# A change to a kernel

A Trainium2 kernel in raw Bass. Each change is traced through the code before it is run; then its result is given, and at the end why.

## The inputs

From the reference program:

~~~python
kernel_name = 'mk_adj_ffn_d1_adj_r2_6849b8'
~~~

The reference program's inputs, by name, type and shape:

~~~text
x: float32 [8, 1024, 128]
adj: int32 [1024, 1024]
L0_gnn_W: float32 [128, 128]
L0_gnn_a: float32 [256, 1]
L0_ffn_Wq_pk: float32 [128, 1024]
L0_ffn_pk_keys: float32 [2, 128, 8, 64]
L0_ffn_Wq: float32 [128, 1024]
L0_ffn_keys_table: float32 [131072, 128]
L0_ffn_values_table: float32 [131072, 128]
L0_ffn_Wo: float32 [1024, 128]
~~~

## The kernel

This version passes the check below.

~~~python
from contextlib import ExitStack
import concourse.bass as bass
from concourse import mybir
ALU = mybir.AluOpType
ACT = mybir.ActivationFunctionType
F32 = mybir.dt.float32
BF16 = mybir.dt.bfloat16
I32 = mybir.dt.int32
U32 = mybir.dt.uint32
AX_X = mybir.AxisListType.X
P = 128
BATCH = 8
N = 1024
TILES = N // P
HEADS = 8
DK = 64
TOPK = 16
NUM_KV = P * P
KV = 2 * P
RING = 4
UNITS = TILES
PE_ROWS = 8
EPS = 1e-5
ALPHA = 0.2
LEAD = 2
SUMMED = UNITS - LEAD
BIG = 1e30
TAKEN = -3e38
STAIRS = [(0, 1, 16), (1, 1, 8), (2, 2, 5), (4, 4, 3), (8, 8, 1)]
CAND = sum(i * j for _, i, j in STAIRS)
def gat_and_product_key_attention(nc, x, adj, W, WT, a, WqpkT, keysT, Wq, table, Wo, out):
    with ExitStack() as ctx:
        def sb(name, shape, dt=F32):
            return ctx.enter_context(nc.sbuf_tensor(name, shape, dt))
        def bank(name, shape):
            return ctx.enter_context(nc.psum_tensor(name, shape, F32))
        def sem(name):
            return ctx.enter_context(nc.semaphore(name))
        ident = sb("ident", [P, P])
        causal = sb("causal", [P, P])
        rank_u = sb("rank_u", [P, CAND, TOPK], U32)
        rank = sb("rank", [P, CAND, TOPK], BF16)
        head_row = sb("head_row", [P, HEADS])
        mask = sb("mask", [P, TILES, N])
        w_ext = sb("w_ext", [P, P + 1])
        w_t = sb("w_t", [P, P])
        a_sb = sb("a_sb", [P, 2])
        a_ext = sb("a_ext", [P, P + 1])
        w_dst = sb("w_dst", [P, P])
        pk = sb("pk", [P, HEADS, 2, P])
        wq = sb("wq", [P, HEADS, P])
        wo = sb("wo", [P, HEADS, P])
        wq_cur = sb("wq_cur", [P, P])
        xin = sb("xin", [P, TILES, P])
        hn = sb("hn", [P, N])
        hnT = sb("hnT", [P, N])
        wh = sb("wh", [P, TILES, P + 1])
        dst = sb("dst", [P, N])
        edge = sb("edge", [P, N])
        row = sb("row", [P, 16])
        stat = sb("stat", [P, TILES, 6])
        mv = sb("mv", [P, TILES, 2])
        rstd = sb("rstd", [P, TILES])
        hp = sb("hp", [P, P])
        hneg = sb("hneg", [P, P])
        x1 = sb("x1", [P, P])
        xn = sb("xn", [P, P])
        gstat = sb("gstat", [P, 6])
        gmv = sb("gmv", [P, 2])
        acc = sb("acc", [P, 2, TILES * P])
        xnT = sb("xnT", [P, 2, TILES * P])
        xt = sb("xt", [P, 2, P])
        side = sb("side", [P, 2, 2, TOPK])
        sidx = sb("sidx", [P, 2, TOPK], U32)
        left = sb("left", [P, 2, P])
        cand = sb("cand", [P, 2, CAND])
        cleft = sb("cleft", [P, CAND])
        top = sb("top", [P, TOPK])
        ntop = sb("ntop", [P, 1])
        pos = sb("pos", [P, TOPK], U32)
        posb = sb("posb", [P, TOPK], BF16)
        is_at = sb("is_at", [P, CAND, TOPK], BF16)
        hot = sb("hot", [P, CAND, TOPK])
        ew = sb("ew", [P, TOPK])
        ewsum = sb("ewsum", [P, 2])
        wgt = sb("wgt", [P, UNITS, TOPK])
        idx = sb("idx", [P, UNITS, TOPK], U32)
        ring = sb("ring", [P, RING, TOPK, KV])
        part = sb("part", [P, KV])
        kv = sb("kv", [P, TILES, KV])
        diag = sb("diag", [P, PE_ROWS, P])
        kT = sb("kT", [P, TILES * P])
        qT = sb("qT", [P, TILES * P])
        prob = sb("prob", [P, N])
        probT = sb("probT", [P, N])
        oT = sb("oT", [P, P])
        nmax = sb("nmax", [P, 1])
        psum_row = sb("psum_row", [P, 1])
        rz = sb("rz", [P, 1])
        R_MAX, R_M0, R_NM, R_SUM, R_RECIP, R_STD, R_RSTD = range(7)
        ps_v = bank("ps_v", [P, 2, KV])
        ps_t = bank("ps_t", [P, 3, P])
        ps_w = bank("ps_w", [P, 4 * P])
        ps_s = bank("ps_s", [P, N])
        ps_p = bank("ps_p", [P, 2, 4 * P])
        ps_o = bank("ps_o", [P, 2, P])
        pw_ps = ps_w[:, 0:KV]
        wh_ps = ps_w[:, KV:KV + P + 1]
        ps_sim = ps_v[:, 0, :]
        ps_part = ps_v[:, 1, :]
        oT_ps = ps_o[:, 0, :]
        y_ps = ps_o[:, 1, :]
        w_dma = sem("w_dma")
        in_dma = sem("in_dma")
        adj_dma = sem("adj_dma")
        x_dma = sem("x_dma")
        out_dma = sem("out_dma")
        rows_dma = [sem(f"rows_dma{t}") for t in range(UNITS)]
        consts = sem("consts")
        dve_step = sem("dve_step")
        a_ready = sem("a_ready")
        masked = sem("masked")
        pk_mm = sem("pk_mm")
        pk_copied = sem("pk_copied")
        aux_mm = sem("aux_mm")
        aux_copied = sem("aux_copied")
        hvar = sem("hvar")
        hstd = sem("hstd")
        hn_ready = sem("hn_ready")
        hn_tp = sem("hn_tp")
        hnT_copied = sem("hnT_copied")
        wh_mm = sem("wh_mm")
        wh_copied = sem("wh_copied")
        dst_mm = sem("dst_mm")
        dst_copied = sem("dst_copied")
        g_edge = sem("g_edge")
        g_exp = sem("g_exp")
        g_tp = sem("g_tp")
        g_tp_copied = sem("g_tp_copied")
        g_mm = sem("g_mm")
        g_neg = sem("g_neg")
        g_elu = sem("g_elu")
        g_var = sem("g_var")
        g_std = sem("g_std")
        g_xn = sem("g_xn")
        g_xnT = sem("g_xnT")
        g_xnT_copied = sem("g_xnT_copied")
        xt_copied = sem("xt_copied")
        sim_mm = sem("sim_mm")
        sim_read = sem("sim_read")
        wq_copied = sem("wq_copied")
        q_mm = sem("q_mm")
        q_copied = sem("q_copied")
        top_ready = sem("top_ready")
        exp_top = sem("exp_top")
        idx_ready = sem("idx_ready")
        rows_summed = sem("rows_summed")
        diag_ready = sem("diag_ready")
        pw_mm = sem("pw_mm")
        k_tp = sem("k_tp")
        k_copied = sem("k_copied")
        s_mm = sem("s_mm")
        max_ready = sem("max_ready")
        p_exp = sem("p_exp")
        p_tp = sem("p_tp")
        p_copied = sem("p_copied")
        o_mm = sem("o_mm")
        o_copied = sem("o_copied")
        y_mm = sem("y_mm")
        y_added = sem("y_added")
        sp_mark = sem("sp_mark")
        pool_mark = sem("pool_mark")
        act_mark = sem("act_mark")
        dve_mark = sem("dve_mark")
        HALVES = [1 + (t >= 4) for t in range(TILES)]
        HALVES_ALL = sum(HALVES)
        def halves(n, t):
            return n * HALVES_ALL + sum(HALVES[:t])
        wpk_t = ring[0:DK, 0, :, :].rearrange("p a b -> p (a b)")[:, 0:2 * HEADS * P] \
            .rearrange("p (m n) -> p m n", n=P)
        keys_t = ring[0:DK, 1, :, :].rearrange("p a b -> p (a b)")[:, 0:2 * HEADS * P] \
            .rearrange("p (m n) -> p m n", n=P)
        block = ctx.enter_context(nc.Block())
        @block.sync
        def _(sp):
            sp.dma_start(xin[:], x[0].rearrange("(t p) d -> p t d", p=P)).then_inc(x_dma, 16)
            sp.dma_start(w_t[:], WT).then_inc(w_dma, 16)
            sp.dma_start(a_sb[:], a).then_inc(w_dma, 16)
            sp.dma_start(w_ext[:, 0:P], W).then_inc(w_dma, 16)
            sp.dma_start(mask[:].bitcast(I32), adj.rearrange("(t p) n -> p t n", p=P)).then_inc(adj_dma, 16)
            sp.dma_start(wpk_t, WqpkT).then_inc(in_dma, 16)
            sp.dma_start(keys_t, keysT).then_inc(in_dma, 16)
            sp.dma_start(wq[:], Wq.rearrange("p (h n) -> p h n", h=HEADS)).then_inc(in_dma, 16)
            sp.dma_start(wo[:], Wo.rearrange("(h p) n -> p h n", p=P)).then_inc(in_dma, 16)
            def stores(b):
                for t in range(TILES):
                    sp.wait_ge(y_added, b * HEADS * UNITS + (HEADS - 1) * UNITS + t + 1)
                    sp.sem_inc(sp_mark, 1)
                    src = acc[:, bass.ds(b % 2, 1), t * P:(t + 1) * P].rearrange("p o n -> p (o n)")
                    dst_ = out[bass.ds(b, 1), t * P:(t + 1) * P, :].rearrange("o p n -> (o p) n")
                    sp.dma_start(dst_, src).then_inc(out_dma, 16)
            def load(b):
                sp.wait_ge(g_xn, b * TILES)
                sp.sem_inc(sp_mark, 1)
                sp.dma_start(xin[:], x[bass.ds(b, 1)].rearrange("o (t p) d -> (o p) t d", p=P)) \
                    .then_inc(x_dma, 16)
            load(1)
            with sp.Fori(2, BATCH) as b:
                load(b)
                stores(b - 2)
            stores(BATCH - 2)
            stores(BATCH - 1)
            sp.wait_ge(out_dma, BATCH * TILES * 16)
        @block.gpsimd
        def _(pool):
            nc.gpsimd.memset(ident[:], 0.0).then_inc(consts, 1)
            nc.gpsimd.memset(causal[:], 0.0).then_inc(consts, 1)
            nc.gpsimd.iota(rank_u[:], pattern=[[1, CAND], [0, TOPK]], base=0, channel_multiplier=0).then_inc(consts, 1)
            for h in range(HEADS):
                nc.gpsimd.memset(head_row[:, h:h + 1], float(h * NUM_KV)).then_inc(consts, 1)
            pool.wait_ge(consts, 3 + HEADS)
            nc.gpsimd.affine_select(out=ident[:], in_=ident[:], compare_op=ALU.not_equal, fill=1.0,
                                    base=0, pattern=[[-1, P]], channel_multiplier=1).then_inc(consts, 1)
            nc.gpsimd.affine_select(out=causal[:], in_=causal[:], compare_op=ALU.is_ge, fill=-BIG,
                                    base=0, pattern=[[-1, P]], channel_multiplier=1).then_inc(consts, 1)
            def gathers(t):
                for k in range(TOPK):
                    pool.indirect_dma_start(
                        out=ring[:, t % RING, k, :], out_offset=None, in_=table,
                        in_offset=bass.IndirectOffsetOnAxis(ap=idx[:, t, k:k + 1], axis=0),
                        bounds_check=HEADS * NUM_KV - 1, oob_is_err=True).then_inc(rows_dma[t], 16)
            for t in range(UNITS):
                pool.wait_ge(idx_ready, t + 1)
                if t == 0:
                    pool.wait_ge(pk_mm, 4)
                if t >= RING:
                    pool.wait_ge(rows_summed, t - RING + 1)
                gathers(t)
            with pool.Fori(1, BATCH * HEADS) as n:
                for t in range(UNITS):
                    pool.wait_ge(idx_ready, n * UNITS + t + 1)
                    pool.wait_ge(rows_summed, n * UNITS + t - RING + 1)
                    pool.sem_inc(pool_mark, 1)
                    gathers(t)
        @block.scalar
        def _(act):
            def projection(bn):
                act.wait_ge(hvar, bn + 1)
                nc.scalar.activation(rstd[:], mv[:, :, 1], ACT.Sqrt).then_inc(hstd, 1)
                for c in range(2):
                    act.wait_ge(hn_tp, 2 * bn + c + 1)
                    nc.scalar.copy(hnT[:, c * 512:(c + 1) * 512], ps_p[:, c, :]).then_inc(hnT_copied, 1)
                for t in range(TILES):
                    act.wait_ge(wh_mm, TILES * bn + t + 1)
                    nc.scalar.copy(wh[:, t, :], ps_p[:, t % 2, 0:P + 1]).then_inc(wh_copied, 1)
                for c in range(2):
                    act.wait_ge(dst_mm, 2 * bn + c + 1)
                    nc.scalar.copy(dst[:, c * 512:(c + 1) * 512], ps_p[:, c, :]).then_inc(dst_copied, 1)
            def graph_exp(g):
                act.wait_ge(g_edge, g + 1)
                nc.scalar.activation(hn[:], edge[:], ACT.Exp, bias=row[:, R_NM:R_NM + 1],
                                     accum_out=row[:, R_SUM:R_SUM + 1]).then_inc(g_exp, 1)
            def graph_copy(g):
                for c in range(2):
                    act.wait_ge(g_tp, 2 * g + c + 1)
                    nc.scalar.copy(hnT[:, c * 512:(c + 1) * 512], ps_p[:, c, :]).then_inc(g_tp_copied, 1)
            def graph_elu(g):
                act.wait_ge(g_neg, g + 1)
                nc.scalar.activation(hneg[:], hneg[:], ACT.Exp).then_inc(g_elu, 1)
            def graph_sqrt(g):
                act.wait_ge(g_var, g + 1)
                nc.scalar.activation(row[:, R_STD:R_STD + 1], row[:, R_STD:R_STD + 1], ACT.Sqrt).then_inc(g_std, 1)
            def graph_keep(bn, it, g):
                act.wait_ge(g_xnT, g + 1)
                act.sem_inc(act_mark, 1)
                nc.scalar.copy(xnT[:, bass.ds(bn % 2, 1), bass.ds(it * P, P)].rearrange("p o n -> p (o n)"),
                               ps_t[:, 1, :]).then_inc(g_xnT_copied, 1)
            def choose_begin(b, a_unit, t):
                if not isinstance(a_unit, int) or a_unit >= 2:
                    act.wait_ge(q_mm, a_unit - 1)
                act.wait_ge(g_xnT_copied, b * TILES + t + 1)
                act.sem_inc(act_mark, 1)
                nc.scalar.copy(xt[:, t % 2, :],
                               xnT[:, bass.ds(b % 2, 1), t * P:(t + 1) * P].rearrange("p o n -> p (o n)")) \
                    .then_inc(xt_copied, 1)
            def choose_query(a_unit, t):
                act.wait_ge(q_mm, a_unit + 1)
                nc.scalar.mul(qT[:, t * P:(t + 1) * P], ps_t[:, 2, :], float(P) ** -0.5).then_inc(q_copied, 1)
            def choose_softmax(a_unit):
                act.wait_ge(top_ready, a_unit + 1)
                nc.scalar.activation(ew[:], top[:], ACT.Exp, bias=ntop[:, 0:1],
                                     accum_out=ewsum[:, 0:1]).then_inc(exp_top, 1)
            def query_weights(h, heads_done):
                act.wait_ge(q_mm, heads_done * UNITS)
                act.sem_inc(act_mark, 1)
                nc.scalar.copy(wq_cur[:], wq[:, bass.ds(h, 1), :].rearrange("p o n -> p (o n)")) \
                    .then_inc(wq_copied, 1)
            def diagonals(n, t):
                act.wait_ge(pw_mm, n * UNITS + t)
                act.wait_ge(idx_ready, n * UNITS + t + 1)
                for k in range(PE_ROWS):
                    nc.scalar.mul(diag[:, k, :], ident[:], wgt[:, t, k:k + 1]).then_inc(diag_ready, 1)
            def attend_begin(n, t):
                act.wait_ge(k_tp, n * UNITS + t + 1)
                nc.scalar.copy(kT[:, t * P:(t + 1) * P], ps_t[:, 0, :]).then_inc(k_copied, 1)
            def attend(n, t):
                cols = (t + 1) * P
                act.wait_ge(max_ready, n * UNITS + t + 1)
                nc.scalar.activation(prob[:, 0:cols], ps_s[:, 0:cols], ACT.Exp, bias=nmax[:, 0:1],
                                     accum_out=psum_row[:, 0:1]).then_inc(p_exp, 1)
                for c in range(HALVES[t]):
                    m = min(512, cols - 512 * c)
                    act.wait_ge(p_tp, halves(n, t) + c + 1)
                    nc.scalar.copy(probT[:, c * 512:c * 512 + m], ps_p[:, c, 0:m]).then_inc(p_copied, 1)
                act.wait_ge(o_mm, n * UNITS + t + 1)
                nc.scalar.copy(oT[:], oT_ps).then_inc(o_copied, 1)
            act.wait_ge(aux_mm, 1)
            nc.scalar.copy(w_ext[:, P:P + 1], wh_ps[:, 0:1]).then_inc(aux_copied, 1)
            nc.scalar.copy(w_dst[:], wh_ps[:, 1:P + 1]).then_inc(aux_copied, 1)
            projection(0)
            for g in range(4):
                act.wait_ge(pk_mm, g + 1)
                nc.scalar.copy(pk[:].rearrange("p h s n -> p (h s n)")[:, g * 512:(g + 1) * 512],
                               ps_s[:, g % 2 * 512:(g % 2 + 1) * 512]).then_inc(pk_copied, 1)
            act.wait_ge(in_dma, 4 * 16)
            nc.scalar.copy(wq_cur[:], wq[:, 0, :]).then_inc(wq_copied, 1)
            graph_exp(0)
            graph_copy(0)
            for it in range(TILES):
                if it >= LEAD:
                    diagonals(0, it - LEAD)
                graph_elu(it)
                graph_sqrt(it)
                graph_keep(0, it, it)
                choose_begin(0, it, it)
                choose_query(it, it)
                if it < TILES - 1:
                    graph_exp(it + 1)
                    graph_copy(it + 1)
                choose_softmax(it)
            choose_begin(0, UNITS, 0)
            diagonals(0, SUMMED)
            query_weights(1, 1)
            def head(b, h, n, graph, ahead, first=False):
                if ahead and not first:
                    query_weights((h + 1) % HEADS, n + 1)
                for t in range(UNITS):
                    if graph:
                        g = n + TILES
                        if t == 1:
                            graph_exp(g)
                        if t == 2:
                            graph_copy(g)
                        if t == 4:
                            graph_elu(g)
                        if t == 5:
                            graph_sqrt(g)
                        if t == 6:
                            graph_keep(b + 1, h, g)
                    if t:
                        attend(n, t - 1)
                    elif not first:
                        attend(n - 1, UNITS - 1)
                    if ahead:
                        t1 = (t + 1) % UNITS
                        n1 = n + 1 + (t + 1) // UNITS
                        choose_begin(n1 // HEADS if graph else BATCH - 1, n1 * UNITS + t1, t1)
                        choose_softmax((n + 1) * UNITS + t)
                    attend_begin(n, t)
                    if t < UNITS - 1:
                        if not first or t + 1 > SUMMED:
                            diagonals(n, t + 1)
                    elif ahead:
                        diagonals(n + 1, 0)
                    if ahead:
                        choose_query((n + 1) * UNITS + t, t)
                if not ahead:
                    attend(n, UNITS - 1)
            projection(1)
            head(0, 0, 0, True, True, True)
            with act.Fori(1, HEADS) as h:
                head(0, h, h, True, True)
            with act.Fori(1, BATCH - 1) as b:
                projection(b + 1)
                with act.Fori(0, HEADS) as h:
                    head(b, h, b * HEADS + h, True, True)
            last = BATCH - 1
            with act.Fori(0, HEADS - 1) as h:
                head(last, h, last * HEADS + h, False, True)
            head(last, HEADS - 1, BATCH * HEADS - 1, False, False)
        @block.tensor
        def _(pe):
            def projection(bn):
                if not isinstance(bn, int):
                    pe.wait_ge(p_copied, halves((bn - 1) * HEADS, 0) - HALVES[-1])
                elif bn:
                    pe.wait_ge(g_tp_copied, 2 * TILES)
                for c in range(2):
                    pe.wait_ge(hn_ready, TILES * bn + 4 * c + 4)
                    for j in range(4):
                        t = 4 * c + j
                        ins = nc.tensor.transpose(ps_p[:, c, j * P:(j + 1) * P], hn[:, t * P:(t + 1) * P], ident[:])
                    ins.then_inc(hn_tp, 1)
                pe.wait_ge(hnT_copied, 2 * bn + 2)
                if isinstance(bn, int) and bn == 0:
                    pe.wait_ge(aux_copied, 2)
                for t in range(TILES):
                    if t >= 2:
                        pe.wait_ge(wh_copied, TILES * bn + t - 1)
                    nc.tensor.matmul(ps_p[:, t % 2, 0:P + 1], hnT[:, t * P:(t + 1) * P], w_ext[:],
                                     start=True, stop=True).then_inc(wh_mm, 1)
                pe.wait_ge(wh_copied, TILES * (bn + 1))
                for c in range(2):
                    nc.tensor.matmul(ps_p[:, c, :], w_dst[:], hnT[:, c * 512:(c + 1) * 512],
                                     start=True, stop=True).then_inc(dst_mm, 1)
            def graph_transposes(g):
                pe.wait_ge(g_exp, g + 1)
                for c in range(2):
                    for j in range(4):
                        t = 4 * c + j
                        ins = nc.tensor.transpose(ps_p[:, c, j * P:(j + 1) * P], hn[:, t * P:(t + 1) * P], ident[:])
                    ins.then_inc(g_tp, 1)
            def graph_sum(bn, g, place):
                pe.wait_ge(wh_copied, TILES * (bn + 1))
                pe.wait_ge(g_neg, g)
                pe.wait_ge(g_tp_copied, 2 * g + 2)
                for j in range(TILES):
                    ins = nc.tensor.matmul(place[:, 0:P], hnT[:, j * P:(j + 1) * P], wh[:, j, 0:P],
                                           start=(j == 0), stop=(j == TILES - 1))
                ins.then_inc(g_mm, 1)
            def graph_turn(g, queries):
                pe.wait_ge(g_xn, g + 1)
                pe.wait_ge(g_xnT_copied, g)
                pe.wait_ge(q_copied, queries)
                nc.tensor.transpose(ps_t[:, 1, :], xn[:], ident[:]).then_inc(g_xnT, 1)
            def similarities(h, a_unit, t):
                pe.wait_ge(xt_copied, a_unit + 1)
                pe.wait_ge(sim_read, a_unit)
                if isinstance(a_unit, int) and a_unit == 0:
                    pe.wait_ge(pk_copied, 4)
                nc.tensor.matmul(ps_sim, xt[:, t % 2, :],
                                 pk[:, bass.ds(h, 1), :, :].rearrange("p o s n -> p (o s n)"),
                                 start=True, stop=True).then_inc(sim_mm, 1)
            def query(a_unit, t):
                pe.wait_ge(q_copied, a_unit)
                pe.wait_ge(wq_copied, heads_made[0])
                nc.tensor.matmul(ps_t[:, 2, :], wq_cur[:], xt[:, t % 2, :], start=True, stop=True) \
                    .then_inc(q_mm, 1)
            heads_made = [1]
            def weigh(n, t, graph):
                u = n * UNITS + t
                pe.wait_ge(rows_dma[t], (n + 1) * TOPK * 16)
                pe.wait_ge(diag_ready, (u + 1) * PE_ROWS)
                pe.wait_ge(rows_summed, u)
                if t == 4 and graph:
                    pe.wait_ge(g_neg, n + TILES + 1)
                for k in range(PE_ROWS):
                    ins = nc.tensor.matmul(pw_ps, diag[:, k, :], ring[:, t % RING, k, :],
                                           start=(k == 0), stop=(k == PE_ROWS - 1))
                ins.then_inc(pw_mm, 1)
            def turn_keys(n, t):
                u = n * UNITS + t
                pe.wait_ge(rows_summed, u + 1)
                pe.wait_ge(q_copied, min((n + 1) * UNITS + t, BATCH * HEADS * UNITS) if isinstance(n, int)
                           else (n + 1) * UNITS + t)
                if t == 6:
                    pe.wait_ge(g_xnT_copied, graph_rows[0])
                nc.tensor.transpose(ps_t[:, 0, :], kv[:, t, 0:P], ident[:]).then_inc(k_tp, 1)
            def scores(n, t):
                u = n * UNITS + t
                if isinstance(n, int) and u == 0:
                    pe.wait_ge(g_neg, TILES)
                pe.wait_ge(k_copied, u + 1)
                pe.wait_ge(p_exp, u)
                q = qT[:, t * P:(t + 1) * P]
                cols = (t + 1) * P
                for c in range(HALVES[t]):
                    m = min(512, cols - 512 * c)
                    nc.tensor.matmul(ps_s[:, c * 512:c * 512 + m], q, kT[:, c * 512:c * 512 + m],
                                     start=True, stop=(c < HALVES[t] - 1))
                nc.tensor.matmul(ps_s[:, t * P:cols], ident[:], causal[:], start=False, stop=True) \
                    .then_inc(s_mm, 1)
            batch_made = [1]
            def attend(h, n, t, graph):
                u = n * UNITS + t
                first_unit = isinstance(u, int) and u == 0
                pe.wait_ge(p_exp, u + 1)
                pe.wait_ge(p_copied, halves(n, t))
                if t == 1 and graph:
                    pe.wait_ge(g_tp_copied, graph_rows[0] * 2)
                if t == UNITS - 1 or first_unit:
                    pe.wait_ge(dst_copied, batch_made[0] * 2)
                for c in range(HALVES[t]):
                    for j in range(4 * c, min(4 * c + 4, t + 1)):
                        ins = nc.tensor.transpose(ps_p[:, c, (j % 4) * P:(j % 4 + 1) * P],
                                                  prob[:, j * P:(j + 1) * P], ident[:])
                    ins.then_inc(p_tp, 1)
                pe.wait_ge(y_added, u)
                pe.wait_ge(p_copied, halves(n, t) + HALVES[t])
                for j in range(t + 1):
                    ins = nc.tensor.matmul(oT_ps, kv[:, j, P:KV], probT[:, j * P:(j + 1) * P],
                                           start=(j == 0), stop=(j == t))
                ins.then_inc(o_mm, 1)
                pe.wait_ge(o_copied, u + 1)
                nc.tensor.matmul(y_ps, oT[:], wo[:, bass.ds(h, 1), :].rearrange("p o n -> p (o n)"),
                                 start=True, stop=True).then_inc(y_mm, 1)
            graph_rows = [None]
            pe.wait_ge(w_dma, 3 * 16)
            pe.wait_ge(a_ready, 2)
            nc.tensor.matmul(wh_ps, w_t[:], a_ext[:], start=True, stop=True).then_inc(aux_mm, 1)
            pe.wait_ge(consts, 5 + HEADS)
            projection(0)
            pe.wait_ge(in_dma, 4 * 16)
            for g in range(4):
                if g >= 2:
                    pe.wait_ge(pk_copied, g - 1)
                for j in range(4):
                    m = 4 * g + j
                    ins = nc.tensor.matmul(ps_s[:, (4 * (g % 2) + j) * P:(4 * (g % 2) + j + 1) * P],
                                           wpk_t[:, m, :], keys_t[:, m, :], start=True, stop=True)
                ins.then_inc(pk_mm, 1)
            pe.wait_ge(dst_copied, 2)
            graph_transposes(0)
            graph_sum(0, 0, ps_s)
            for it in range(TILES):
                graph_turn(it, it)
                similarities(0, it, it)
                query(it, it)
                if it >= LEAD:
                    weigh(0, it - LEAD, False)
                if it < TILES - 1:
                    graph_transposes(it + 1)
                    graph_sum(0, it + 1, ps_s)
            pe.wait_ge(rows_summed, SUMMED)
            similarities(1, UNITS, 0)
            def head(b, h, n, graph, ahead, first=False):
                heads_made[0] = n + 2
                batch_made[0] = b + 2 if graph else BATCH
                graph_rows[0] = n + TILES + 1 if graph else BATCH * TILES
                for t in range(UNITS):
                    if graph and t == 3:
                        pe.wait_ge(rows_summed, n * UNITS + t)
                        graph_sum(b + 1, n + TILES, wh_ps)
                    if not first or t >= SUMMED:
                        weigh(n, t, graph)
                    if graph:
                        if t == 2:
                            pe.wait_ge(p_copied, halves(n, 1))
                            graph_transposes(n + TILES)
                        if t == 6:
                            graph_turn(n + TILES, (n + 1) * UNITS + t)
                    if t:
                        attend(h, n, t - 1, graph)
                    elif not first:
                        attend((h + HEADS - 1) % HEADS, n - 1, UNITS - 1, graph)
                    turn_keys(n, t)
                    if ahead:
                        t1 = (t + 1) % UNITS
                        n1 = n + 1 + (t + 1) // UNITS
                        similarities(n1 % HEADS, n1 * UNITS + t1, t1)
                    scores(n, t)
                    if ahead:
                        query((n + 1) * UNITS + t, t)
                if not ahead:
                    attend(h, n, UNITS - 1, graph)
            projection(1)
            head(0, 0, 0, True, True, True)
            with pe.Fori(1, HEADS) as h:
                head(0, h, h, True, True)
            with pe.Fori(1, BATCH - 1) as b:
                projection(b + 1)
                with pe.Fori(0, HEADS) as h:
                    head(b, h, b * HEADS + h, True, True)
            last = BATCH - 1
            with pe.Fori(0, HEADS - 1) as h:
                head(last, h, last * HEADS + h, False, True)
            head(last, HEADS - 1, BATCH * HEADS - 1, False, False)
        @block.vector
        def _(dve):
            steps = [0]
            def step(ins):
                steps[0] += 1
                ins.then_inc(dve_step, 1)
                return steps[0]
            def after(count):
                dve.wait_ge(dve_step, count)
            def clear_steps():
                after(steps[0])
                dve.sem_clear(dve_step)
                steps[0] = 0
            def projection(bn):
                dve.wait_ge(x_dma, 16 * (bn + 1))
                for t in range(TILES):
                    c = step(nc.vector.bn_stats(stat[:, t, :], xin[:, t, :]))
                after(c)
                for t in range(TILES):
                    c = step(nc.vector.bn_aggr(mv[:, t, :], stat[:, t, :]))
                after(c)
                nc.vector.tensor_scalar(mv[:, :, 1], mv[:, :, 1], EPS, None, ALU.add).then_inc(hvar, 1)
                dve.wait_ge(hstd, bn + 1)
                c = step(nc.vector.reciprocal(rstd[:], rstd[:]))
                after(c)
                dve.wait_ge(g_mm, TILES * bn)
                for t in range(TILES):
                    nc.vector.tensor_scalar(hn[:, t * P:(t + 1) * P], xin[:, t, :], mv[:, t, 0:1],
                                            rstd[:, t:t + 1], ALU.subtract, ALU.mult).then_inc(hn_ready, 1)
            def graph_edges(bn, it, g):
                src = wh[:, bass.ds(it, 1), P:P + 1].rearrange("p o n -> p (o n)")
                m = mask[:, bass.ds(it, 1), :].rearrange("p o n -> p (o n)")
                dve.wait_ge(dst_copied, 2 * bn + 2)
                dve.wait_ge(g_exp, g)
                c = step(nc.vector.tensor_tensor(edge[:], dst[:], m, ALU.add))
                after(c)
                c = step(nc.vector.tensor_reduce(row[:, R_MAX:R_MAX + 1], edge[:], AX_X, ALU.max))
                c = step(nc.vector.tensor_scalar(edge[:], edge[:], src, None, ALU.add))
                after(c)
                c1 = step(nc.vector.tensor_scalar(row[:, R_M0:R_M0 + 1], row[:, R_MAX:R_MAX + 1], src, None, ALU.add))
                after(c1)
                c1 = step(nc.vector.scalar_tensor_tensor(
                    out=row[:, R_M0:R_M0 + 1], in0=row[:, R_M0:R_M0 + 1], scalar=ALPHA,
                    in1=row[:, R_M0:R_M0 + 1], op0=ALU.mult, op1=ALU.max))
                after(c1)
                c1 = step(nc.vector.tensor_scalar(row[:, R_NM:R_NM + 1], row[:, R_M0:R_M0 + 1], -1.0, None, ALU.mult))
                after(c1)
                nc.vector.scalar_tensor_tensor(out=edge[:], in0=edge[:], scalar=ALPHA, in1=edge[:],
                                               op0=ALU.mult, op1=ALU.max).then_inc(g_edge, 1)
            def graph_elu(it, g, place):
                dve.wait_ge(g_exp, g + 1)
                c = step(nc.vector.reciprocal(row[:, R_RECIP:R_RECIP + 1], row[:, R_SUM:R_SUM + 1]))
                after(c)
                dve.wait_ge(g_mm, g + 1)
                c = step(nc.vector.tensor_scalar(hp[:], place[:, 0:P], row[:, R_RECIP:R_RECIP + 1], None, ALU.mult))
                after(c)
                nc.vector.tensor_scalar(hneg[:], hp[:], 0.0, None, ALU.min).then_inc(g_neg, 1)
                xrow = xin[:, bass.ds(it, 1), :].rearrange("p o n -> p (o n)")
                c = step(nc.vector.scalar_tensor_tensor(out=x1[:], in0=hp[:], scalar=0.0, in1=xrow,
                                                        op0=ALU.max, op1=ALU.add))
                after(c)
            def graph_out(bn, it, g, first):
                dve.wait_ge(g_elu, g + 1)
                c = step(nc.vector.scalar_tensor_tensor(out=x1[:], in0=hneg[:], scalar=-1.0, in1=x1[:],
                                                        op0=ALU.add, op1=ALU.add))
                after(c)
                c = step(nc.vector.bn_stats(gstat[:], x1[:]))
                if not first:
                    dve.wait_ge(out_dma, 16 * TILES * (bn - 1))
                c1 = step(nc.vector.tensor_scalar(
                    acc[:, bass.ds(bn % 2, 1), bass.ds(it * P, P)].rearrange("p o n -> p (o n)"),
                    x1[:], 0.0, None, ALU.add))
                after(c)
                c = step(nc.vector.bn_aggr(gmv[:], gstat[:]))
                after(c)
                nc.vector.tensor_scalar(row[:, R_STD:R_STD + 1], gmv[:, 1:2], EPS, None, ALU.add).then_inc(g_var, 1)
            def graph_norm(g):
                dve.wait_ge(g_std, g + 1)
                c = step(nc.vector.reciprocal(row[:, R_RSTD:R_RSTD + 1], row[:, R_STD:R_STD + 1]))
                after(c)
                dve.wait_ge(g_xnT, g)
                nc.vector.tensor_scalar(xn[:], x1[:], gmv[:, 0:1], row[:, R_RSTD:R_RSTD + 1],
                                        ALU.subtract, ALU.mult).then_inc(g_xn, 1)
            row_sum = [0]
            def add_row(n, t, k):
                w = wgt[:, t, k:k + 1]
                rows = ring[:, t % RING, k, :]
                if k == PE_ROWS:
                    row_sum[0] = step(nc.vector.tensor_scalar(ps_part, rows, w, None, ALU.mult))
                    return
                after(row_sum[0])
                row_sum[0] = step(nc.vector.scalar_tensor_tensor(
                    out=part[:] if k == TOPK - 1 else ps_part, in0=rows, scalar=w, in1=ps_part,
                    op0=ALU.mult, op1=ALU.add))
            def sum_rows(n, t):
                dve.wait_ge(pw_mm, n * UNITS + t + 1)
                if t == 0:
                    dve.wait_ge(o_mm, n * UNITS)
                after(row_sum[0])
                nc.vector.tensor_tensor(kv[:, t, :], part[:], pw_ps, ALU.add).then_inc(rows_summed, 1)
            def no_row(n, t, k):
                pass
            def choose_sets(h, t, a_unit):
                sim = [ps_sim[:, s * P:(s + 1) * P] for s in range(2)]
                dve.wait_ge(sim_mm, a_unit + 1)
                dve.sem_inc(dve_mark, 1)
                m = [step(nc.vector.max(side[:, s, 0, 0:8], sim[s])) for s in range(2)]
                for s in range(2):
                    after(m[s])
                    m[s] = step(nc.vector.match_replace(left[:, s, :], side[:, s, 0, 0:8], sim[s], TAKEN))
                for s in range(2):
                    step(nc.vector.max_index(sidx[:, s, 0:8], side[:, s, 0, 0:8], sim[s]))
                for s in range(2):
                    after(m[s])
                    m[s] = step(nc.vector.max(side[:, s, 0, 8:16], left[:, s, :]))
                for s in range(2):
                    after(m[s])
                    m[s] = step(nc.vector.max_index(sidx[:, s, 8:16], side[:, s, 0, 8:16], left[:, s, :]))
                after(m[0])
                hrow = head_row[:, bass.ds(h, 1)]
                c = step(nc.vector.tensor_scalar(side[:, 0, 1, :], sidx[:, 0, :], hrow, None, ALU.add))
                after(m[1])
                nc.vector.tensor_scalar(side[:, 1, 1, :], sidx[:, 1, :], float(P), None, ALU.mult) \
                    .then_inc(sim_read, 1)
                return c
            def choose_sums(n, t, a_unit, c, add):
                add(n, t, PE_ROWS)
                add(n, t, PE_ROWS + 1)
                dve.wait_ge(sim_read, a_unit + 1)
                after(c)
                at = 0
                for i0, ni, nj in STAIRS:
                    o = cand[:, :, at:at + ni * nj].rearrange("p c (i j) -> p c i j", j=nj)
                    s0 = side[:, 0, :, i0:i0 + ni].unsqueeze(3).broadcast_to([P, 2, ni, nj])
                    s1 = side[:, 1, :, 0:nj].unsqueeze(2).broadcast_to([P, 2, ni, nj])
                    c = step(nc.vector.tensor_tensor(o, s0, s1, ALU.add))
                    at += ni * nj
                add(n, t, PE_ROWS + 2)
                after(c)
                c = step(nc.vector.max(top[:, 0:8], cand[:, 0, :]))
                add(n, t, PE_ROWS + 3)
                after(c)
                c = step(nc.vector.match_replace(cleft[:], top[:, 0:8], cand[:, 0, :], TAKEN))
                step(nc.vector.max_index(pos[:, 0:8], top[:, 0:8], cand[:, 0, :]))
                add(n, t, PE_ROWS + 4)
                after(c)
                c = step(nc.vector.max(top[:, 8:16], cleft[:]))
                add(n, t, PE_ROWS + 5)
                after(c)
                nc.vector.tensor_scalar(ntop[:], top[:, 0:1], -1.0, None, ALU.mult).then_inc(top_ready, 1)
                c = step(nc.vector.max_index(pos[:, 8:16], top[:, 8:16], cleft[:]))
                add(n, t, PE_ROWS + 6)
                after(c)
                c = step(nc.vector.tensor_copy(posb[:], pos[:]))
                add(n, t, PE_ROWS + 7)
                after(c)
                return step(nc.vector.tensor_tensor(
                    is_at[:], rank[:], posb[:].unsqueeze(1).broadcast_to([P, CAND, TOPK]), ALU.is_equal))
            def choose_rows(t, a_unit, c):
                after(c)
                c = step(nc.vector.tensor_tensor(hot[:], is_at[:],
                                                 cand[:, 1, :].unsqueeze(2).broadcast_to([P, CAND, TOPK]), ALU.mult))
                dve.wait_ge(exp_top, a_unit + 1)
                c1 = step(nc.vector.reciprocal(ewsum[:, 1:2], ewsum[:, 0:1]))
                after(c1)
                step(nc.vector.tensor_scalar(wgt[:, t, :], ew[:], ewsum[:, 1:2], None, ALU.mult))
                after(c)
                with nc.allow_low_precision("row numbers, whole and under 2**24"):
                    nc.vector.tensor_reduce(idx[:, t, :], hot[:].rearrange("p c k -> p k c"), AX_X, ALU.add).then_inc(idx_ready, 1)
            dve.wait_ge(consts, 5 + HEADS)
            step(nc.vector.tensor_copy(rank[:], rank_u[:]))
            step(nc.vector.memset(row[:], 0.0))
            dve.wait_ge(w_dma, 3 * 16)
            nc.vector.tensor_copy(a_ext[:, 0:1], a_sb[:, 0:1]).then_inc(a_ready, 1)
            nc.vector.tensor_copy(a_ext[:, 1:P + 1], a_sb[:, 1:2].broadcast_to([P, P])).then_inc(a_ready, 1)
            projection(0)
            dve.wait_ge(adj_dma, 16)
            for t in range(TILES):
                c = step(nc.vector.tensor_scalar(mask[:, t, :], mask[:, t, :].bitcast(I32), 0, -BIG,
                                                 ALU.is_le, ALU.mult))
            after(c)
            graph_edges(0, 0, 0)
            for it in range(TILES):
                graph_elu(it, it, ps_s)
                graph_out(0, it, it, True)
                graph_norm(it)
                if it < TILES - 1:
                    graph_edges(0, it + 1, it + 1)
                c = choose_sets(0, it, it)
                if it >= LEAD:
                    dve.wait_ge(rows_dma[it - LEAD], TOPK * 16)
                    c = choose_sums(0, it - LEAD, it, c, add_row)
                    sum_rows(0, it - LEAD)
                else:
                    c = choose_sums(0, it, it, c, no_row)
                choose_rows(it, it, c)
            clear_steps()
            def row_max(n, t):
                dve.wait_ge(s_mm, n * UNITS + t + 1)
                nc.vector.tensor_reduce(nmax[:], ps_s[:, 0:(t + 1) * P], AX_X, ALU.max, negate=True) \
                    .then_inc(max_ready, 1)
            def add_head(b, n, t):
                u = n * UNITS + t
                dve.wait_ge(p_exp, u + 1)
                c = step(nc.vector.reciprocal(rz[:], psum_row[:]))
                after(c)
                dve.wait_ge(y_mm, u + 1)
                place = acc[:, bass.ds(b % 2, 1), t * P:(t + 1) * P].rearrange("p o n -> p (o n)")
                nc.vector.scalar_tensor_tensor(out=place, in0=y_ps, scalar=rz[:, 0:1], in1=place,
                                               op0=ALU.mult, op1=ALU.add).then_inc(y_added, 1)
            def head(b, h, n, graph, ahead, first=False):
                for t in range(UNITS):
                    a_unit = (n + 1) * UNITS + t
                    if ahead:
                        c = choose_sets((h + 1) % HEADS, t, a_unit)
                    if t:
                        row_max(n, t - 1)
                    elif not first:
                        row_max(n - 1, UNITS - 1)
                    dve.wait_ge(rows_dma[t], (n + 1) * TOPK * 16)
                    if first and t < SUMMED:
                        c = choose_sums(n, t, a_unit, c, no_row)
                        choose_rows(t, a_unit, c)
                    elif ahead:
                        c = choose_sums(n, t, a_unit, c, add_row)
                        sum_rows(n, t)
                        choose_rows(t, a_unit, c)
                    else:
                        dve.wait_ge(sim_mm, BATCH * HEADS * UNITS + 1)
                        for k in range(PE_ROWS, TOPK):
                            add_row(n, t, k)
                        sum_rows(n, t)
                    if t:
                        add_head(b, n, t - 1)
                    elif not first:
                        add_head((n - 1) // HEADS, n - 1, UNITS - 1)
                    if graph:
                        g = n + TILES
                        if t == 0:
                            graph_edges(b + 1, h, g)
                        if t == 3:
                            graph_elu(h, g, wh_ps)
                        if t == 4:
                            graph_out(b + 1, h, g, first)
                        if t == 5:
                            graph_norm(g)
                if not ahead:
                    row_max(n, UNITS - 1)
                    add_head(b, n, UNITS - 1)
                clear_steps()
            projection(1)
            head(0, 0, 0, True, True, True)
            with dve.Fori(1, HEADS) as h:
                head(0, h, h, True, True)
            with dve.Fori(1, BATCH - 1) as b:
                projection(b + 1)
                clear_steps()
                with dve.Fori(0, HEADS) as h:
                    head(b, h, b * HEADS + h, True, True)
            last = BATCH - 1
            with dve.Fori(0, HEADS - 1) as h:
                head(last, h, last * HEADS + h, False, True)
            head(last, HEADS - 1, BATCH * HEADS - 1, False, False)
def kernel(x, adj, L0_gnn_W, L0_gnn_a, L0_ffn_Wq_pk, L0_ffn_pk_keys, L0_ffn_Wq, L0_ffn_keys_table,
           L0_ffn_values_table, L0_ffn_Wo):
    import numpy as np
    import concourse.bacc as bacc
    from concourse.bass_utils import run_bass_kernel_spmd
    f = np.asarray
    W = f(L0_gnn_W)
    ins = {
        "x": f(x), "adj": f(adj), "W": W, "WT": W.T, "a": f(L0_gnn_a).reshape(2, P).T,
        "WqpkT": f(L0_ffn_Wq_pk).reshape(P, 2, HEADS, DK).transpose(3, 2, 1, 0).reshape(DK, 2 * HEADS, P),
        "keysT": f(L0_ffn_pk_keys).transpose(3, 2, 0, 1).reshape(DK, 2 * HEADS, P),
        "Wq": f(L0_ffn_Wq),
        "table": np.concatenate([f(L0_ffn_keys_table), f(L0_ffn_values_table)], axis=1),
        "Wo": f(L0_ffn_Wo),
    }
    nc = bacc.Bacc("TRN2", target_bir_lowering=False, num_devices=1)
    arrays, args = {}, []
    for name, v in ins.items():
        v = np.ascontiguousarray(v)
        arrays[f"in_{name}"] = v
        args.append(nc.dram_tensor(f"in_{name}", v.shape, mybir.dt.from_np(v.dtype), kind="ExternalInput").ap())
    args.append(nc.dram_tensor("out_x", (BATCH, N, P), F32, kind="ExternalOutput").ap())
    gat_and_product_key_attention(nc, *args)
    return run_bass_kernel_spmd(nc, [arrays], core_ids=[0]).results[0]["out_x"]
~~~

## The check

Each version is built for the chip and then run in the instruction-level simulator with its race detector on. The run must end, and the outputs must be finite and agree with the reference within bounds. A version can fail by a data race, a semaphore race, a deadlock, NaN or inf, wrong values, a read of memory that it has not written, or a refusal by the build. The simulator fills memory that was never written with NaN and refuses most reads of bytes that still belong to an earlier tile.

## Change 1, to the kernel above

~~~diff
--- before.py
+++ after.py
@@ -73,12 +73,10 @@
         side = sb("side", [P, 2, 2, TOPK])
         sidx = sb("sidx", [P, 2, TOPK], U32)
         left = sb("left", [P, 2, P])
-        cand = sb("cand", [P, 2, CAND])
         cleft = sb("cleft", [P, CAND])
         top = sb("top", [P, TOPK])
         ntop = sb("ntop", [P, 1])
         pos = sb("pos", [P, TOPK], U32)
-        posb = sb("posb", [P, TOPK], BF16)
         is_at = sb("is_at", [P, CAND, TOPK], BF16)
         hot = sb("hot", [P, CAND, TOPK])
         ew = sb("ew", [P, TOPK])
@@ -99,7 +97,7 @@
         rz = sb("rz", [P, 1])
         R_MAX, R_M0, R_NM, R_SUM, R_RECIP, R_STD, R_RSTD = range(7)
         ps_v = bank("ps_v", [P, 2, KV])
-        ps_t = bank("ps_t", [P, 3, P])
+        ps_t = bank("ps_t", [P, 4, P])
         ps_w = bank("ps_w", [P, 4 * P])
         ps_s = bank("ps_s", [P, N])
         ps_p = bank("ps_p", [P, 2, 4 * P])
@@ -110,6 +108,8 @@
         ps_part = ps_v[:, 1, :]
         oT_ps = ps_o[:, 0, :]
         y_ps = ps_o[:, 1, :]
+        cand = ps_t[:, 3, 0:2 * CAND].rearrange("p (c k) -> p c k", k=CAND)
+        posb = ps_t[:, 3, 2 * CAND:2 * CAND + TOPK]
         w_dma = sem("w_dma")
         in_dma = sem("in_dma")
         adj_dma = sem("adj_dma")
@@ -728,11 +728,11 @@
                 c = step(nc.vector.max_index(pos[:, 8:16], top[:, 8:16], cleft[:]))
                 add(n, t, PE_ROWS + 6)
                 after(c)
-                c = step(nc.vector.tensor_copy(posb[:], pos[:]))
+                c = step(nc.vector.tensor_copy(posb, pos[:]))
                 add(n, t, PE_ROWS + 7)
                 after(c)
                 return step(nc.vector.tensor_tensor(
-                    is_at[:], rank[:], posb[:].unsqueeze(1).broadcast_to([P, CAND, TOPK]), ALU.is_equal))
+                    is_at[:], rank[:], posb.unsqueeze(1).broadcast_to([P, CAND, TOPK]), ALU.is_equal))
             def choose_rows(t, a_unit, c):
                 after(c)
                 c = step(nc.vector.tensor_tensor(hot[:], is_at[:],
~~~

### Trace

1. Hunks in order.
 - Hunk 1 drops the SBUF tensors `cand` `[P, 2, CAND]` F32 and `posb` `[P, TOPK]` BF16.
 - Hunk 2 grows `ps_t` from `[P, 3, P]` to `[P, 4, P]`.
 - Hunk 3 makes `cand` a view of `ps_t[:, 3, 0:2*CAND]` and `posb` a view of `ps_t[:, 3, 2*CAND:2*CAND+TOPK]`, so `posb` becomes F32.
 - Hunk 4 drops `[:]` from the two uses of `posb`. No wait or increment changes.

2. Does it fit? `STAIRS` gives 16 + 8 + 10 + 12 + 8 = 54, so `cand` takes 108 columns and `posb` columns 108 to 123 of 128. `ps_t` is 4·128·4 = 2048 bytes, exactly one bank. The tensors need `ps_v` 1, `ps_t` 1, `ps_w` 1, `ps_s` 2, `ps_p` 2 and `ps_o` 1 banks, which is 8 of 8. Space closes.

3. Are the operands legal? Every user of the two names in the printed code is on the vector engine, which reads and writes PSUM; no gpsimd instruction or DMA touches them.
 - Writes are F32, a 4-byte dtype, for the stair sums and for `tensor_copy(posb, pos[:])`.
 - `is_at` takes `rank` from SBUF and `posb` from PSUM. `hot` takes `is_at` from SBUF and `cand` from PSUM. Each has only one PSUM tensor.
 - The stair sums read `side` from SBUF. `max`, `match_replace` and `max_index` read `cand` as they already read `sim` in `ps_v`.

4. Are the values and first reads sound? `posb` holds 0 to 53, exact in F32, and compares equal to `rank` as before. All 54 columns of both planes are written by the five stairs before `max(top[:, 0:8], cand[:, 0, :])`, under `after(c)`. A PE write with `start=True` clears accumulation bits over the bank, not data, and nothing accumulates in `ps_t`. The values close.

5. Who else uses this bank? PE writes `ps_t[:, 0]` in `turn_keys`, `ps_t[:, 1]` in `graph_turn` and `ps_t[:, 2]` in `query`. ACT reads them in `attend_begin`, `graph_keep` and `choose_query`. The Trainium skill's PSUM page states that two of these engines on the same bank and quadrant at once raise a collision, disjoint columns included. So each vector access to slot 3 now needs an order against all of these.

6. First trip, `it = 0`. PE issues `similarities(0, 0, 0)`, which increments `sim_mm` to 1, then `query(0, 0)`, which waits `q_copied` ≥ 0 and `wq_copied` ≥ 1 and writes `ps_t[:, 2, :]`. ACT's `choose_query` then reads that slot after `q_mm` ≥ 1.
 The vector engine passes `sim_mm` ≥ 1, runs `choose_sets`, and writes `cand` after `sim_read` ≥ 1, its own increment, and `after(c)`. Does any of these imply `q_mm` or `q_copied`? None does: `sim_mm` is raised by the matmul before the query. The wait on `exp_top`, which follows `choose_query` on ACT, stands in `choose_rows` after `hot` has already read `cand`. Nothing orders the query's write or ACT's read against the stair sums. This is an unordered pair in one bank.

7. Does `graph_turn` add another at `it = 0`? Its copy by `graph_keep` precedes `choose_begin`, then `xt_copied`, then the similarity, so `ps_t[:, 1]` is settled before `sim_mm`. That one is ordered.

8. Middle trip, inside `head`, `n = 1`, `t = 2`, unit 10. The vector engine runs `choose_sums`, then `sum_rows(n, t)`, whose `rows_summed` reaches 11, and then `choose_rows`, whose `hot` reads `cand[:, 1, :]`. PE's `turn_keys` waits `rows_summed` ≥ 11 and `q_copied` ≥ 18, the latter for units already turned into queries. Then it transposes into `ps_t[:, 0, :]`. So the semaphore releases PE just as the vector engine goes on to read the same bank, and ACT's `attend_begin` follows. Nothing holds PE until `hot` ends. This pair recurs through the steady state.

9. Last trip, `head(last, HEADS - 1, ..., False, False)`: `ahead` is false, so neither `cand` nor `posb` is touched; only earlier heads are affected.

10. Could the change stall? No wait was added or removed, so no new cycle can appear. The original `ps_v` sharing shows the contrast: there `turn_keys` waits `rows_summed` before the next `similarities`, keeping `ps_part` and `ps_sim` apart, while slot 3 of `ps_t` has no such line.

11. Weighing: space, dtypes and values close. The fault is the bank shared by PE, ACT and the vector engine without order, met first with `query(0, 0)` and its ACT read against the stair sums, and again with `turn_keys` against `hot`. The forecast is a race report for a PSUM bank conflict.

Verdict before the run: it fails with a data race (chance of passing: 4 in 100).

### Result

The version failed with a data race.

~~~text
PsumBankConflict: PSUM bank conflict (core 0): DVE WRITE(ps_t) and the earlier PE WRITE(ps_t) both use PSUM bank 1, partitions 0-31, and nothing orders them: the earlier instruction is PE instruction #54 and engine DVE is only synchronized with PE instructions through #53.
Prior Instruction I-3042 :  PE Matmult wait:S[wq_copied]>=1 out=[dt.float32@ps_t_set+256:[[512, 128], [1, 128]]] in=[dt.float32@xt_set:[[256, 128], [1, 128]], dt.float32@wq_cur_set:[[128, 128], [1, 128]]] start_tensor_calc=True stop_tensor_calc=True tile_size=(128, 128) tile_position=(0, 0)  update:S[q_mm]++1
Current Instruction I-5531 : DVE TensorTensor wait:S[dve_step]>=58 out=[dt.float32@ps_t_set+384:[[512, 128], [54, 2], [1, 16]]] in=[dt.float32@side_set:[[64, 128], [16, 2], [0, 16]], dt.float32@side_set+32:[[64, 128], [1, 32]]] op=AluOpType.add  update:S[dve_step]++1
~~~

## Trying a fix

Step 6 found it: prior PE Matmult I-3042, instruction #54, is `query` writing `ps_t_set+256`; DVE TensorTensor I-5531 writes the stair sums at `+384`, synchronized only through #53. Step 8's `turn_keys` pair and `graph_turn` with `graph_keep` at `t == 6` need ordering too.

~~~diff
--- before.py
+++ after.py
@@ -462,4 +462,6 @@
                 u = n * UNITS + t
                 pe.wait_ge(rows_summed, u + 1)
+                pe.wait_ge(idx_ready, min((n + 1) * UNITS + t + 1, BATCH * HEADS * UNITS) if isinstance(n, int)
+                           else (n + 1) * UNITS + t + 1)
                 pe.wait_ge(q_copied, min((n + 1) * UNITS + t, BATCH * HEADS * UNITS) if isinstance(n, int)
                            else (n + 1) * UNITS + t)
@@ -765,4 +767,5 @@
                     graph_edges(0, it + 1, it + 1)
                 c = choose_sets(0, it, it)
+                dve.wait_ge(q_copied, it + 1)
                 if it >= LEAD:
                     dve.wait_ge(rows_dma[it - LEAD], TOPK * 16)
@@ -796,4 +799,8 @@
                         row_max(n - 1, UNITS - 1)
                     dve.wait_ge(rows_dma[t], (n + 1) * TOPK * 16)
+                    if ahead:
+                        dve.wait_ge(q_copied, a_unit)
+                    if graph and t == 6:
+                        dve.wait_ge(g_xnT_copied, n + TILES + 1)
                     if first and t < SUMMED:
                         c = choose_sums(n, t, a_unit, c, no_row)
~~~

Vector use of slot 3 now starts after the last query copy, and at `t == 6` after `graph_keep`; `idx_ready` holds `turn_keys` until `hot` ends. The new risk is a cycle. `idx_ready` needs only `weigh`, the previous query and a softmax that ACT reaches before `attend_begin`, so none appears. The last head's count is capped at 512. Space is unchanged. A pass is likely, with an overlooked pair the main doubt. Chance of passing: 86 in 100.

The patched version passed the check.

The run confirms that the four added waits together leave no conflict that the check reports, and that they close no cycle; the patched version was not run on a chip. The list of what `idx_ready` needs was too short: in `head` it also needs the similarities of the unit it counts and the preceding unit's scores, through `row_max`, at `t == 0` the preceding unit's `o_mm`, through `sum_rows`, and at `t == 6` the copy by `graph_keep`. PE and ACT issue all of these before the `turn_keys` and `attend_begin` of that trip, so they close no cycle either. The patch cures the fault and keeps `cand` and `posb` in PSUM. It gives up the overlap of `turn_keys` and `attend_begin` with `choose_rows`, and that of `query`, `choose_query` and the `graph_turn` copy with the stair sums. No run tested the `idx_ready` wait or the `t == 6` wait alone.

## Why change 1 failed

The rule, from the Trainium skill's PSUM page, goes by bank and quadrant: two engines must be ordered there even on disjoint columns. Before the change the vector engine touched no part of the `ps_t` bank. That absence was the protection, and `exp_top` comes too late to replace it.

On a chip (not run) the accesses may overlap; the page then gives error 1004 and mostly dropped vector writes.

The trace in hindsight. The forecast was right. Step 6 decided it, and the message names its first pair, `query(0, 0)` against the stair sums. Step 6's other party, ACT's read in `choose_query`, is not in the message. Recounting gives 54 candidates, 108 + 16 columns, 8 banks and, in step 8, `rows_summed` 11 and `q_copied` 18.

Step 8's second fault, `turn_keys` against `hot`, stands in the code: `rows_summed` rises before `hot` reads `cand`. The checker stopped earlier, so no run showed it. Step 7 settles `graph_turn` only for `it = 0`; inside `head` at `t == 6` it had no order against that trip's vector accesses. Step 8 also leaves out that inside `head` the `query` and `choose_query` at the end of a trip had no order against the next trip's stair sums, since `sim_mm` and `s_mm` are raised before that query. The patched version orders all of these pairs with waits.

To carry over. When a scratch tile moves from SBUF into spare columns of a PSUM bank, list every other engine's access to that bank, in the quadrants the tile uses, and find the wait that orders each one. A wait on an earlier instruction of the same engine, as `sim_mm` before `query`, does not cover the next.
